# A change to a kernel

A Trainium2 kernel in raw Bass. Each change is traced through the code before it is run; then its result is given, and at the end why.

## The inputs

The reference program's inputs, by name, type and shape:

~~~text
x: float32 [4, 512, 512]
ctx_2048: float32 [4, 64, 512]
mask_BxS2_bk0: bool [4, 64]
L0_attn_Wq: float32 [2048, 512]
L0_attn_Wk: float32 [512, 512]
L0_attn_Wv: float32 [512, 512]
L0_attn_Wo: float32 [512, 2048]
L0_ffn_router_weight: float32 [8, 512]
L0_ffn_router_bias: float32 [8]
L0_ffn_gate_up_proj: float32 [8, 512, 1024]
L0_ffn_gate_up_proj_bias: float32 [8, 1024]
L0_ffn_down_proj: float32 [8, 512, 512]
L0_ffn_down_proj_bias: float32 [8, 512]
~~~

## The kernel

This version passes the check below. Parts that the changes do not touch are left out, as marked.

~~~python
from contextlib import ExitStack
import numpy as np
import concourse.bass as bass
from concourse import mybir
F32 = mybir.dt.float32
F32R = mybir.dt.float32r
U32 = mybir.dt.uint32
U8 = mybir.dt.uint8
I32 = mybir.dt.int32
BF16 = mybir.dt.bfloat16
ALU = mybir.AluOpType
ACT = mybir.ActivationFunctionType
AX = mybir.AxisListType
P = 128
B, L, D = 4, 512, 512
T = B * L
# ... lines 17 to 22 left out
E, I = 8, 512
IB = I // P
# ... lines 25 to 31 left out
PASSES = ((0, 0), (0, 1), (1, 0))
TILE = 256
NT = 2 * T // TILE + E - 1
REGIONS = E * T // TILE + NT
NX = NT - E
# ... lines 37 to 46 left out
def wait(eng, sem, value):
    if isinstance(value, int) and value <= 0:
        return
    eng.wait_ge(sem, value)
def ln_stats(nc, dve, s, norms):
# ... lines 52 to 57 left out
    for pre, t, src, stats, mv, var_eps in norms:
        k = t % 2
        dve.wait_ge(s[pre + "aggr_done"], t + 1)
        nc.vector.tensor_scalar(var_eps[:, k, 0:1], mv[:, k, 1:2], EPS, None, ALU.add).then_inc(s[pre + "eps_done"], 1)
        nc.vector.tensor_scalar(var_eps[:, k, 1:2], mv[:, k, 0:1], -1.0, None, ALU.mult).then_inc(s[pre + "eps_done"], 1)
def ln_norm(nc, pool, s, pre, t, src, dst, var_eps, half, rstd):
# ... lines 64 to 67 left out
    nc.gpsimd.tensor_scalar(dst, src, var_eps[:, k, 1:2], rstd[:, k:k + 1], ALU.add, ALU.mult).then_inc(s[pre + "norm_done"], 1)
def decoder_layer(nc, x, ctx, ctx_cols, mem_mask, wqkv, wo_rows, router_cols, router_b, gu_w, gu_b, down_w, down_b,
                  cos_t, sin_t, causal_t, ident_t, iota_t, out):
    stack = ExitStack()
    with stack:
# ... lines 73 to 144 left out
        def pe_scores(pe, n, m, h, kb):
            pe.wait_ge(s["k_lo_done"], 2 * m + 2)
            pe.wait_ge(s["q_lo_done"], 2 * m + 1 + (h >= 2))
            for k, blocks in enumerate(((3,), (2,), (1, 0))):
                wait(pe, s["masked_done"], 4 * n - (3, 2, 0)[k])
                for i in blocks:
                    cols = P * (i + 1) if i else 2 * P
                    at = 2 * P if i == 0 else 0
# ... lines 153 to 237 left out
        def act_split(dst, src, sem_):
            nc.scalar.activation(dst, src, ACT.Copy).then_inc(sem_, 1)
# ... lines 240 to 324 left out
        def dve_lo(dst, src, hi, sem_):
            nc.vector.tensor_tensor(dst, src, hi.bitcast(F32), ALU.subtract).then_inc(sem_, 1)
        def dve_masked(dve, n, hb):
            wait(dve, s["ptrans_done"], 3 * n - 6)
            for i in (3, 2, 1, 0):
# ... lines 330 to 333 left out
                at = 2 * P if i == 0 else 0
# ... lines 335 to 351 left out
        def dve_q_lo(dve, m, r, mb):
# ... lines 353 to 355 left out
            nc.vector.tensor_tensor(q_st[0:HD, c, :], rope[HD:P, (mb + r) % 2, :], q_st[HD:P, c, :].bitcast(F32), ALU.subtract).then_inc(s["q_lo_done"], 1)
# ... lines 357 to 359 left out
        def w1_lo(vec, eng, g, r):
            eng.wait_ge(s["w1_hi_done"], 3 * g + (2, 3, 1)[r])
            vec.tensor_tensor(w1[1][:, :, r * P:(r + 1) * P], w1_raw[:, :, r * P:(r + 1) * P],
                              w1[0][:, :, r * P:(r + 1) * P].bitcast(F32), ALU.subtract).then_inc(s["w1_lo_done"], 1)
# ... lines 364 to 371 left out
        def dve_oadd(dve, n, odd, pairs_before):
# ... lines 373 to 375 left out
            nc.vector.tensor_tensor(o_f[r:r + HD, :], O_BANK[0:HD, :], o_part, ALU.add).then_inc(s["oadd_done"], 1)
# ... lines 377 to 379 left out
        def dve_woacc(dve, m, b, t, src=WO_BANK):
            dve.wait_ge(s["wo_done"], 4 * m + t + 1)
            tile = x_res[:, b * QB + t, :]
            nc.vector.tensor_tensor(tile, src[:, :], tile, ALU.add).then_inc(s["wo_out_done"], 1)
# ... lines 384 to 427 left out
        def pool_rope(pool, m, r, mb):
            pool.wait_ge(s["rope_in"], 3 * m + r + 1)
            rows = HD if r == 0 else P
            nc.gpsimd.tensor_tensor(rot[0:rows, :], rot[0:rows, :], sin[0:rows, :], ALU.mult).then_inc(s["rot_sin"], 1)
            pool.wait_ge(s["rot_sin"], 3 * m + r + 1)
            nc.gpsimd.tensor_tensor(rope[0:rows, (mb + r) % 2, :], rope[0:rows, (mb + r) % 2, :], rot[0:rows, :], ALU.add).then_inc(s["rope_sum"], 1)
        def pool_norm(pool, n, hb):
            pool.wait_ge(s["recip_done"], n + 1)
            settled(pool)
            for i in (3, 2, 1, 0):
                row = probs[:, hb, P_AT[i]:P_AT[i] + (i + 1) * P]
                nc.gpsimd.tensor_scalar(row, row, row_inv[:, hb, i:i + 1], 0.0, ALU.mult, ALU.add).then_inc(s["pnorm_done"], 1)
        def pool_k_lo(pool, m, mb):
            pool.wait_ge(s["rope_hi"], 6 * m + 2)
            wait(pool, s["pnorm_done"], 16 * m - 8)
            for half_ in range(2):
                nc.gpsimd.tensor_tensor(k_lo[half_ * HD:(half_ + 1) * HD, mb, :], rope[0:HD, mb, :], k_hi[0:HD, mb, :].bitcast(F32),
                                        ALU.subtract).then_inc(s["k_lo_done"], 1)
# ... lines 446 to 469 left out
        def sp_w1(sp, g):
# ... lines 471 to 473 left out
            sp.dma_start(w1_raw[:, :, :], wqkv[bass.ds(g * P, P), :, :]).then_inc(s["w1_in"], 16)
        def sp_w2(sp, g):
# ... lines 476 to 478 left out
            sp.dma_start(w2_raw[:, :, :], wo_rows[bass.ds(g * P, P), :, :]).then_inc(s["w2_in"], 16)
# ... lines 480 to 620 left out
        def st(name, shape, dt=F32):
            return stack.enter_context(nc.sbuf_tensor(name, shape, dt))
        h_rows = nc.dram_tensor("h_rows", (T, ROW), F32, kind="Internal").ap()
        acc = nc.dram_tensor("acc", (T + TILE, D), F32, kind="Internal").ap()
        accr = acc[0:T, :].rearrange("(t p) d -> p t d", p=P)
        h_rowsr = h_rows.rearrange("(t p) d -> p t d", p=P)
        ctx_raw = st("ctx_raw", [P, B, D])
        ctx_hi = st("ctx_hi", [P, B, D], F32R)
        ctx_lo = st("ctx_lo", [P, B, D], F32R)
# ... lines 630 to 634 left out
        ln_t = st("ln_t", [P, 2, D])
        ln_h = st("ln_h", [P, H_BUFS, D])
# ... lines 637 to 668 left out
        at_row = st("at_row", [P, 2 * QB, P], F32R)
        at_lane = st("at_lane", [P, 2 * QB, P], F32R)
        slots = st("slots", [P, P], F32R)
        empty_id = st("empty_id", [P, NT, 2])
# ... lines 673 to 679 stand in the diff
        e_rows = st("e_rows", [P, E + 1])
        e_iota = st("e_iota", [P, E + 1])
        t_iota = st("t_iota", [P, NT])
        k_tile = st("k_tile", [P, E - 1])
# ... lines 684 to 692 left out
        tile_e = st("tile_e", [P, NX])
        tile_hot = st("tile_hot", [P, NT, E + 1])
# ... lines 695 to 698 left out
        gu_raw = st("gu_raw", [P, IB, DC, 2, P])
        dn_raw = st("dn_raw", [P, IB, D])
        gu = [st("gu_hi", [P, IB, DC, 2, P], F32R), st("gu_lo", [P, IB, DC, 2, P], F32R)]
        dn = [st("dn_hi", [P, IB, D], F32R), st("dn_lo", [P, IB, D], F32R)]
# ... lines 703 to 711 stand in the diff
        sh_mul = st("sh_mul", [P, 2, E])
        sh = st("sh", [P, 3, 2])
        gate = st("gate", [P, 2, TILE])
# ... lines 715 to 720 left out
            names2 += [pre + e for e in ("stat_done", "aggr_done", "eps_done", "rstd_done", "norm_done")]
        names2 += ["mem_in", "rw_in", "small_in", "ctx_hi_done", "ctx_lo_done", "ctx_t_in",
                   "mask_tab",
# ... lines 724 to 736 stand in the diff
        IDX_AT = P
        def pe_m_trans(pe, t):
            pe.wait_ge(z["m_norm_done"], t + 1)
# ... lines 740 to 776 left out
        def pe_rank(pe, q):
            if q == 0:
                pe.wait_ge(z["const_done"], CONSTS - 1)
            pe.wait_ge(z["sel_done"], q + 1)
            wait(pe, z["place_done"], 3 * q - 2)
# ... lines 782 to 784 left out
            for t in range(t0 + QB - 1):
                n = QB if t < t0 else t0 + QB - 1 - t
                last = nc.tensor.matmul(to[:, QB - n:QB, :], ones[:, :], chosen[:, t:t + 1, :].to_broadcast([P, n, E]),
                                        start=False, stop=(t == t0 + QB - 2))
            last.then_inc(z["rank_mm"], 1)
# ... lines 790 to 793 left out
        def pe_slots(pe, q):
            for n in range(2 * QB):
                pe.wait_ge(z["row_done"], q + 1)
                pe.wait_ge(z["lane_done"], 2 * QB * q + n + 1)
                last = nc.tensor.matmul(SLOTS[:, 0:P], at_row[:, n, :], at_lane[:, n, :], start=(q == 0 and n == 0),
# ... lines 799 to 809 stand in the diff
            act_split(slots[:, :], SLOTS[:, 0:P], z["slots_done"])
        def dve_first_tiles(dve):
            dve.wait_ge(z["const_done"], CONSTS - 1)
            nc.vector.tensor_tensor(tile_hot[:, 0:E, :], e_iota[:, :].unsqueeze(1).to_broadcast([P, E, E + 1]),
# ... lines 814 to 820 stand in the diff
            nc.vector.scalar_tensor_tensor(out=empty[:, lo:hi], in0=src, scalar=0.0, in1=empty_id[:, :, :].rearrange("p t h -> p (t h)")[:, lo:hi],
                                           op0=ALU.is_equal, op1=ALU.mult).then_inc(z["empty_done"], 1)
            dve.wait_ge(z["empty_done"], mm)
            nc.vector.scalar_tensor_tensor(out=idx[:, lo:hi], in0=src, scalar=-1.0, in1=empty[:, lo:hi],
                                           op0=ALU.add, op1=ALU.add).then_inc(z["idx_done"], 1)
        def act_ctx(act, b):
            act.wait_ge(z["mem_in"], 32)
            act_split(ctx_hi[:, b, :], ctx_raw[:, b, :], z["ctx_hi_done"])
        def pool_ctx(pool, b):
            pool.wait_ge(z["ctx_hi_done"], b + 1)
            nc.gpsimd.tensor_tensor(ctx_lo[:, b, :], ctx_raw[:, b, :], ctx_hi[:, b, :].bitcast(F32), ALU.subtract).then_inc(z["ctx_lo_done"], 1)
        def act_mt(act, t):
            act.wait_ge(z["mt_tr"], t + 1)
            wait(act, z["msc_done"], t)
            nc.scalar.activation(xt[:, :, :], M_TR[:, :].rearrange("p (c n) -> p c n", c=DC), ACT.Copy).then_inc(z["mt_done"], 1)
# ... lines 836 to 839 left out
        def act_at(act, t):
            act.wait_ge(z["at_tr"], t + 1)
            wait(act, z["read_done"], t)
            act_split(a_st[0:MEM, :], A_TR[0:MEM, 0:P], z["at_hi"])
        def act_ht(act, t):
            act.wait_ge(z["ht_tr"], t + 1)
            wait(act, z["log_done"], t - 1)
            nc.scalar.activation(ht[:, t % 2, :, :], H_TR[:, :].rearrange("p (c n) -> p c n", c=DC), ACT.Copy).then_inc(z["ht_done"], 1)
# ... lines 848 to 851 left out
        def dve_logits(dve, t):
            dve.wait_ge(z["log_done"], t + 1)
            wait(dve, z["topi_done"], t - 1)
            nc.vector.tensor_tensor(logits[:, t % 2, :], H_LOG[:, 0:E], rb[:, :], ALU.add).then_inc(z["l1"], 1)
        def dve_m_scores(dve, t):
# ... lines 857 to 859 left out
            nc.vector.tensor_tensor_reduce(out=m_sc[:, k, :], in0=M_SC[:, 0:MEM], in1=mask_add[:, b, :], scale=M_SCALE, scalar=NEG,
                                           op0=ALU.add, op1=ALU.max, accum_out=m_neg[:, k, 0:1]).then_inc(z["m1"], 1)
        def dve_m_neg(dve, t):
            k = t % 2
            dve.wait_ge(z["m1"], t + 1)
            nc.vector.tensor_scalar(m_neg[:, k, 1:2], m_neg[:, k, 0:1], -1.0, None, ALU.mult).then_inc(z["m3"], 1)
# ... lines 866 to 876 left out
        def dve_m_inv(dve, t):
            k = t % 2
            dve.wait_ge(z["msum_inv"], t + 1)
            nc.vector.tensor_tensor(m_inv[:, k, 1:2], m_inv[:, k, 0:1], valid[:, t // QB:t // QB + 1], ALU.mult).then_inc(z["m_inv_done"], 1)
        def dve_q_diff(dve, q):
            t0, t1 = q * QB, q * QB + QB
            dve.wait_ge(z["topi_done"], t1)
            nc.vector.tensor_tensor(g_exp[:, t0:t1, 0], top[:, t0:t1, 1], top[:, t0:t1, 0], ALU.subtract).then_inc(z["diff_done"], 1)
            nc.vector.tensor_copy(top_f[:, t0:t1, :], top_at[:, t0:t1, 0:2]).then_inc(z["diff_done"], 1)
        def dve_q_hot(dve, q):
# ... lines 887 to 890 left out
            nc.vector.tensor_tensor(one_hot[:, t0:t1, :, :].rearrange("p t j e -> p (t j) e"),
                                    top_f[:, t0:t1, :].rearrange("p t j -> p (t j)").unsqueeze(2).to_broadcast([P, 2 * QB, E]),
                                    iota[:, :].unsqueeze(1).to_broadcast([P, 2 * QB, E]), ALU.is_equal).then_inc(z["gate_step"], 1)
            dve.wait_ge(z["gexp_done"], q + 1)
            nc.vector.tensor_scalar(g_den[:, t0:t1], g_exp[:, t0:t1, 1], 1.0, None, ALU.add).then_inc(z["gate_step"], 1)
            dve.wait_ge(z["gate_step"], 5 * q + 1)
            nc.vector.tensor_tensor(chosen[:, t0:t1, :], one_hot[:, t0:t1, 0, :], one_hot[:, t0:t1, 1, :], ALU.add).then_inc(z["sel_done"], 1)
            dve.wait_ge(z["gate_step"], 5 * q + 2)
            nc.vector.reciprocal(g_w[:, t0:t1, 0], g_den[:, t0:t1]).then_inc(z["gate_step"], 1)
        def dve_q_share(dve, q):
            t0, t1 = q * QB, q * QB + QB
            dve.wait_ge(z["gate_step"], 5 * q + 3)
            nc.vector.tensor_tensor(g_w[:, t0:t1, 1], g_w[:, t0:t1, 0], g_exp[:, t0:t1, 1], ALU.mult).then_inc(z["gate_step"], 1)
            dve.wait_ge(z["gate_step"], 5 * q + 4)
            nc.vector.tensor_tensor(pick[:, t0:t1, :, :].rearrange("p t j e -> p (t j) e"),
                                    one_hot[:, t0:t1, :, :].rearrange("p t j e -> p (t j) e"),
                                    g_w[:, t0:t1, :].rearrange("p t j -> p (t j)").unsqueeze(2).to_broadcast([P, 2 * QB, E]), ALU.mult).then_inc(z["gate_step"], 1)
            dve.wait_ge(z["gate_step"], 5 * q + 5)
            nc.vector.tensor_tensor(share[:, t0:t1, :], pick[:, t0:t1, 0, :], pick[:, t0:t1, 1, :], ALU.add).then_inc(z["share_done"], 1)
        def dve_q_place(dve, q):
            t0, t1 = q * QB, q * QB + QB
            dve.wait_ge(z["rank_mm"], q + 1)
            nc.vector.tensor_tensor(place[:, :, :], RANK[:, 0:QB * E].rearrange("p (t e) -> p t e", t=QB),
                                    e_start[:, 0:E].unsqueeze(1).to_broadcast([P, QB, E]), ALU.add).then_inc(z["place_done"], 1)
            dve.wait_ge(z["place_done"], 3 * q + 1)
            for j in range(2):
                last = nc.vector.tensor_tensor(placed[:, :, j, :], one_hot[:, t0:t1, j, :], place[:, :, :], ALU.mult)
                last.then_inc(z["place_done"], 1)
            dve.wait_ge(z["place_done"], 3 * q + 3)
            with nc.allow_low_precision(reason="whole numbers below 2**15, summed in float32"):
                nc.vector.reduce_sum(pos[:, t0:t1, :].rearrange("p t j -> p (t j)"), placed[:, :, :, :].rearrange("p t j e -> p (t j) e"),
                                     AX.X).then_inc(z["pos_done"], 1)
        def dve_q_rows(dve, q):
            here = pos[:, q * QB:(q + 1) * QB, :].rearrange("p t j -> p (t j)")
            dve.wait_ge(z["pos_done"], 4 * q + 1)
            nc.vector.tensor_scalar(pos_hi[:, 0, :], here, 7, None, ALU.logical_shift_right).then_inc(z["pos_done"], 1)
            nc.vector.tensor_scalar(pos_hi[:, 1, :], here, P - 1, None, ALU.bitwise_and).then_inc(z["pos_done"], 1)
            dve.wait_ge(z["pos_done"], 4 * q + 3)
            wait(dve, z["lane_done"], 2 * QB * q)
            nc.vector.tensor_copy(pos_f[:, :, :], pos_hi[:, :, :]).then_inc(z["pos_done"], 1)
            dve.wait_ge(z["pos_done"], 4 * q + 4)
            wait(dve, z["slots_mm"], q)
            nc.vector.tensor_tensor(at_row[:, :, :], lane_iota[:, :].unsqueeze(1).to_broadcast([P, 2 * QB, P]),
                                    pos_f[:, 0, :].unsqueeze(2).to_broadcast([P, 2 * QB, P]), ALU.is_equal).then_inc(z["row_done"], 1)
        def pool_q_lanes(pool, q):
            pool.wait_ge(z["pos_done"], 4 * q + 4)
            wait(pool, z["slots_mm"], q)
            for n in range(2 * QB):
                t = q * QB + n // 2
                nc.gpsimd.tensor_scalar(at_lane[:, n, :], lane_iota[:, :], pos_f[:, 1, n:n + 1], tok_id[:, t:t + 1],
                                        ALU.is_equal, ALU.mult).then_inc(z["lane_done"], 1)
        def dve_q_lanes(dve, q):
            for n in range(2 * QB):
                t = q * QB + n // 2
                nc.vector.tensor_scalar(at_lane[:, n, :], lane_iota[:, :], pos_f[:, 1, n:n + 1], tok_id[:, t:t + 1],
                                        ALU.is_equal, ALU.mult).then_inc(z["lane_done"], 1)
        def dve_table(dve):
# ... lines 948 to 955 left out
            then(nc.vector.tensor_tensor(over[:, :, :], count[:, :].unsqueeze(2).to_broadcast([P, E1, X]),
                                         k_tile[:, :].unsqueeze(1).to_broadcast([P, E1, X]), ALU.is_gt))
            then(nc.vector.reduce_sum(n_tiles[:, :], over[:, :, :], AX.X))
            then(nc.vector.tensor_tensor(summed[:, :, :], n_tiles[:, :].unsqueeze(1).to_broadcast([P, E1, E1]), upto[:, :, :], ALU.mult))
            then(nc.vector.reduce_sum(tiles_to[:, :], summed[:, :, :], AX.X))
            nc.vector.tensor_tensor(tiles_from[:, :], tiles_to[:, :], n_tiles[:, :], ALU.subtract).then_inc(z["table"], 1)
            step[0] += 1
            then(nc.vector.tensor_tensor(passed[:, :, :], tiles_to[:, 0:E].unsqueeze(1).to_broadcast([P, NX, E]),
                                         t_iota[:, 0:NX].unsqueeze(2).to_broadcast([P, NX, E]), ALU.is_le))
            nc.vector.scalar_tensor_tensor(out=shift[:, :], in0=tiles_from[:, :], scalar=-float(TILE // P), in1=e_rows[:, :],
                                           op0=ALU.mult, op1=ALU.add).then_inc(z["table"], 1)
            step[0] += 1
            then(nc.vector.reduce_sum(tile_e[:, :], passed[:, :, :], AX.X))
            nc.vector.tensor_scalar(tile_w[:, :], tile_e[:, :], float(E - 1), None, ALU.min).then_inc(z["table_done"], 1)
            then(nc.vector.tensor_tensor(tile_hot[:, E:NT, :], e_iota[:, :].unsqueeze(1).to_broadcast([P, NX, E1]),
                                         tile_e[:, :].unsqueeze(2).to_broadcast([P, NX, E1]), ALU.is_equal))
            then(nc.vector.tensor_tensor(shifted[:, :, :], tile_hot[:, E:NT, :], shift[:, :].unsqueeze(1).to_broadcast([P, NX, E1]), ALU.mult))
            then(nc.vector.reduce_sum(tile_shift[:, :], shifted[:, :, :], AX.X))
            then(nc.vector.scalar_tensor_tensor(out=tile_row[:, :, 0], in0=t_iota[:, 0:NX], scalar=float(TILE // P), in1=tile_shift[:, :],
                                                op0=ALU.mult, op1=ALU.add))
# ... lines 976 to 982 stand in the diff
        def dve_x_mem(dve, t):
            dve.wait_ge(z["read_done"], t + 1)
            dve.wait_ge(z["m_inv_done"], t + 1)
            nc.vector.scalar_tensor_tensor(out=x_res[:, t, :], in0=A_OUT[:, :], scalar=m_inv[:, t % 2, 1:2], in1=x_res[:, t, :],
                                           op0=ALU.mult, op1=ALU.add).then_inc(z["x_mem"], 1)
        M_AT, EXP_AT, READ_AT, ADD_AT, H_AT, TOP_AT = range(1, 7)
        ROUNDS = TT + TOP_AT + 3
# ... lines 990 to 992 left out
        def on_q(step, k, after):
            q, r = divmod(k - (TOP_AT + QB - 1 + after), QB)
# ... lines 995 to 1003 left out
        def pool_first_lo(pool, n):
            u, half_ = divmod(n, 2)
            rows = slice(half_ * DC // 2, (half_ + 1) * DC // 2)
            pool.wait_ge(z["gu_hi_done"], u + 1)
            nc.gpsimd.tensor_tensor(gu[1][:, u, rows, :, :], gu_raw[:, u, rows, :, :], gu[0][:, u, rows, :, :].bitcast(F32),
                                    ALU.subtract).then_inc(z["gu_lo_first"], 1)
        def sp_gu(sp, e, u):
            tau, ib = divmod(u, IB)
            gu_split(sp, u - IB)
            sp.dma_start(gu_raw[:, ib, :, :, :], gu_w[bass.ds((e * IB + ib) * P, P), :, :, :]).then_inc(z[f"gu_in{ib}"], 16)
            if ib == 0:
# ... lines 1015 to 1023 stand in the diff
                for n in range(H_BUFS):
                    pool.wait_ge(z[f"h_in{n}"], 16 * TT // H_BUFS)
                pool.wait_ge(z["share_in"], 16 * B)
                pool.wait_ge(z["const_done"], CONSTS)
                pool.wait_ge(z["idx_done"], 1)
            if tau == E:
                pool.wait_ge(z["idx_done"], 2)
            wait(pool, z["xtr"], 2 * (tau - 1))
            wait(pool, z["shm_done"], tau - 1)
            for h in range(2):
                nc.gpsimd.indirect_dma_start(out=xg[:, k, h, :], out_offset=None, in_=h_rows,
                                             in_offset=bass.IndirectOffsetOnAxis(ap=idx[:, 2 * tau + h:2 * tau + h + 1], axis=0),
                                             bounds_check=T - 1, oob_is_err=False).then_inc(z[f"rows_in{k}"], 16)
        def pool_y(pool, tau):
# ... lines 1038 to 1044 stand in the diff
                                             in_=y[:, 2 * k + h, :], in_offset=None, compute_op=ALU.add).then_inc(z["y_add"], 16)
        def act_gu_hi(act, u):
            tau, ib = divmod(u, IB)
            act.wait_ge(z[f"gu_in{ib}"], 16 * (tau + 1))
            wait(act, z["gu_mm"], 2 * (u - IB + 1))
            act_split(gu[0][:, ib, :, :, :], gu_raw[:, ib, :, :, :], z["gu_hi_done"])
        def act_dn_hi(act, u):
            tau, ib = divmod(u, IB)
            act.wait_ge(z[f"dn_in{ib}"], 16 * (tau + 1))
            wait(act, z["dn_mm"], u - IB + 1)
            act_split(dn[0][:, ib, :], dn_raw[:, ib, :], z["dn_hi_done"])
        def dve_gu_lo(dve, u):
            ib = u % IB
            dve.wait_ge(z["gu_hi_done"], u + 1)
            dve_lo(gu[1][:, ib, :, :, :], gu_raw[:, ib, :, :, :], gu[0][:, ib, :, :, :], z["gu_lo_done"])
        def dve_dn_lo(dve, u):
            ib = u % IB
            dve.wait_ge(z["dn_hi_done"], u + 1)
            dve_lo(dn[1][:, ib, :], dn_raw[:, ib, :], dn[0][:, ib, :], z["dn_lo_done"])
        def dve_bias(dve, tau):
            k = tau % 2
            dve.wait_ge(z[f"b_in{k}"], 16 * (tau // 2 + 1))
            nc.vector.tensor_tensor(bias[:, k, :, :], bias_raw[:, k, :, :], bias_add[:, :, :], ALU.add).then_inc(z["bias_done"], 1)
        def dve_shares(dve, tau):
            k = tau % 2
            dve.wait_ge(z[f"rows_in{k}"], 32 * (tau // 2 + 1))
# ... lines 1071 to 1077 stand in the diff
            k = tau % 2
            pe.wait_ge(z[f"rows_in{k}"], 32 * (tau // 2 + 1))
            for half_ in range(2):
                wait(pe, z["xt_lo_done"], 2 * (tau - 1) + half_ + 1)
                for c in range(2):
                    for h in range(2):
                        at = (2 * c + h) * P
                        cc = 2 * half_ + c
                        last = nc.tensor.transpose(XT[half_][:, at:at + P], xg[:, k, h, cc * P:(cc + 1) * P], ident[:, :])
                last.then_inc(z["xtr"], 1)
        def act_rows(act, tau):
            k = tau % 2
            wait(act, z["gu_mm"], 2 * IB * (tau - 1))
            for half_ in range(2):
                act.wait_ge(z["xtr"], 2 * tau + half_ + 1)
                act_split(xts[0][:, k, 2 * half_:2 * half_ + 2, :], XT[half_][:, :].rearrange("p (c n) -> p c n", c=2), z["xt_hi_done"])
# ... lines 1094 to 1099 left out
        def pe_gu(pe, u):
            tau, ib = divmod(u, IB)
            k = tau % 2
            gu_split(pe, u)
            if ib == 0:
                pe.wait_ge(z["xt_lo_done"], 2 * tau + 2)
            wait(pe, z["up_done"], u - 2)
            for side in range(2):
                first = True
                for c in range(DC):
                    for sp_, mp in PASSES:
                        last = nc.tensor.matmul(GU_BANK[u % 3][:, side * TILE:(side + 1) * TILE], gu[sp_][:, ib, c, side, :], xts[mp][:, k, c, :],
                                                start=first, stop=(c == DC - 1 and (sp_, mp) == PASSES[-1]))
                        first = False
                last.then_inc(z["gu_mm"], 1)
        def pe_dn(pe, u):
            tau, ib = divmod(u, IB)
# ... lines 1117 to 1134 stand in the diff
        def dve_gu(dve, u):
            tau, ib = divmod(u, IB)
            k, w = tau % 2, u % 2
            if ib == 0:
                dve.wait_ge(z["bias_done"], tau + 1)
            dve.wait_ge(z["gu_mm"], 2 * u + 2)
            nc.vector.tensor_scalar(gate[:, w, :], GU_BANK[u % 3][:, 0:TILE], bias[:, k, ib, 0:1], LIMIT, ALU.add, ALU.min).then_inc(z["gate_done"], 1)
            wait(dve, z["al_done"], u - 1)
            nc.vector.tensor_scalar(up[:, w, :], GU_BANK[u % 3][:, TILE:2 * TILE], bias[:, k, ib, 1:2], LIMIT + 1.0, ALU.add, ALU.min).then_inc(z["up_done"], 1)
        def dve_act(dve, u):
            w = u % 2
            dve.wait_ge(z["sig_done"], u + 1)
            nc.vector.tensor_tensor(sig[:, w, :], sig[:, w, :], gate[:, w, :], ALU.mult).then_inc(z["glu_done"], 1)
            dve.wait_ge(z["glu_done"], u + 1)
            nc.vector.scalar_tensor_tensor(out=up[:, w, :], in0=up[:, w, :], scalar=1.0 - LIMIT, in1=sig[:, w, :],
                                           op0=ALU.max, op1=ALU.mult).then_inc(z["act_done"], 1)
# ... lines 1151 to 1154 left out
        def act_sigmoid(act, u):
            w = u % 2
            act.wait_ge(z["gate_done"], u + 1)
            wait(act, z["act_done"], u - 1)
            nc.scalar.activation(sig[:, w, :], gate[:, w, :], ACT.Sigmoid, scale=ALPHA).then_inc(z["sig_done"], 1)
        def act_hi(act, u):
            w = u % 2
            act.wait_ge(z["act_done"], u + 1)
            wait(act, z["dn_mm"], u - 1)
            act_split(act_st[0][:, w, :], up[:, w, :], z["ah_done"])
        def act_y(act, tau):
            k = tau % 2
            act.wait_ge(z["sh_done"], tau + 1)
            wait(act, z["y_add"], 32 * (tau - 1))
            for h in range(2):
                if h == 0:
                    act.wait_ge(z["y_first"], tau + 1)
                else:
                    act.wait_ge(z["dn_mm"], IB * (tau + 1))
                nc.scalar.activation(y[:, 2 * k + h, :], Y_BANK[(2 * tau + h) % 3][:, :], ACT.Copy, scale=sh[:, tau % 3, h:h + 1]).then_inc(z["ys_done"], 1)
        NU = NT * IB
        with nc.Block() as block:
            @block.sync
            def _(sp):
                ctx_tokens = ctx.rearrange("b m d -> m b d")
                sp.dma_start(ctx_t[:, :, :, :], ctx_cols).then_inc(z["ctx_t_in"], 16)
                sp.dma_start(mask_u8[:, :], mem_mask.rearrange("(o b) m -> o (b m)", o=1).partition_broadcast(P)).then_inc(z["small_in"], 16)
                sp.dma_start(rw[:, :, :], router_cols).then_inc(z["rw_in"], 16)
                for half_ in range(2):
# ... lines 1184 to 1192 stand in the diff
                def share_rows(q):
                    sp.wait_ge(z["share_done"], q + 1)
                    sp.dma_start(h_rowsr[:, q * QB:(q + 1) * QB, D:ROW], share[:, q * QB:(q + 1) * QB, :]).then_inc(z["share_in"], 16)
                for t in range(TT):
                    sp.wait_ge(z["h_norm_done"], t + 1)
                    sp.dma_start(h_rowsr[:, t, 0:D], ln_h[:, t % H_BUFS, :]).then_inc(z[f"h_in{t % H_BUFS}"], 16)
                    if t % QB == QB - 1:
                        b = t // QB
                        sp.dma_start(accr[:, b * QB:(b + 1) * QB, :], x_res[:, b * QB:(b + 1) * QB, :]).then_inc(z["acc_in"], 16)
# ... lines 1202 to 1216 left out
                sp.wait_ge(z["y_add"], 32 * NT)
                sp.dma_start(out.rearrange("b l d -> (b l) d"), acc[0:T, :]).then_inc(z["out_done"], 16)
                sp.wait_ge(z["out_done"], 16)
            @block.tensor
            def _(pe):
                for k in range(ROUNDS):
                    on(lambda t: pe_m_trans(pe, t), k, M_AT)
                    on(lambda t: pe_a_trans(pe, t), k, READ_AT)
                    on(lambda t: pe_h_trans(pe, t), k, H_AT)
                    on(lambda t: pe_m_scores(pe, t), k, M_AT)
                    on(lambda t: pe_read(pe, t), k, READ_AT)
                    on(lambda t: pe_logits(pe, t), k, H_AT)
# ... lines 1229 to 1239 left out
                for u in range(NU):
                    tau, ib = divmod(u, IB)
# ... lines 1242 to 1246 left out
                    if ib == IB - 1 and tau + 2 < NT:
                        pe_rows(pe, tau + 2)
            @block.scalar
            def _(act):
                for k in range(ROUNDS):
# ... lines 1252 to 1255 left out
                    on(lambda t: act_ht(act, t), k, H_AT)
                    on(lambda t: act_m_exp(act, t), k, EXP_AT)
                    if M_AT < k < M_AT + B:
                        act_ctx(act, k - M_AT)
                    on_q(lambda q: act_gate_exp(act, q), k, 0)
                    if TOP_AT < k <= TOP_AT + IB:
# ... lines 1262 to 1270 stand in the diff
                    tau, ib = divmod(u, IB)
                    act_sigmoid(act, u)
                    if u + IB < NU:
                        act_gu_hi(act, u + IB)
                    act_hi(act, u)
                    if u + 1 < NU:
                        act_dn_hi(act, u + 1)
                    if ib == 2 and tau + 1 < NT:
                        act_rows(act, tau + 1)
                    if ib == 1 and tau:
                        act_y(act, tau - 1)
                act_y(act, NT - 1)
            @block.vector
            def _(dve):
                for k in range(ROUNDS):
                    if k == 0:
                        nc.vector.memset(count[:, :], 0.0).then_inc(z["bias_add_done"], 1)
# ... lines 1288 to 1300 left out
                    if k == M_AT:
# ... lines 1302 to 1304 left out
                        nc.vector.tensor_scalar(mask_add[:, :, :], mask_f[:, :, :], -1.0, -MASKED / M_SCALE, ALU.add, ALU.mult).then_inc(z["mask_tab"], 1)
# ... lines 1306 to 1309 left out
                    if k == EXP_AT:
                        dve.wait_ge(z["small_in"], 48)
                        nc.vector.tensor_tensor(upto[:, :, :], e_iota[:, :].unsqueeze(1).to_broadcast([P, E + 1, E + 1]),
                                                e_iota[:, :].unsqueeze(2).to_broadcast([P, E + 1, E + 1]), ALU.is_le).then_inc(z["bias_add_done"], 1)
                    on(lambda t: dve_at(dve, t), k, READ_AT)
                    on(lambda t: dve_logits(dve, t), k, TOP_AT)
                    on(lambda t: dve_top(dve, t), k, TOP_AT)
                    on(lambda t: dve_top_at(dve, t), k, TOP_AT)
                    on_q(lambda q: dve_q_diff(dve, q), k, 0)
                    on(lambda t: dve_m_sum(dve, t), k, EXP_AT)
                    on_q(lambda q: dve_q_place(dve, q), k, 2)
# ... lines 1321 to 1335 stand in the diff
                    tau, ib = divmod(u, IB)
                    dve_gu(dve, u)
                    if u == 0:
                        dve_idx(dve, 2, 2 * E, 2 * NT, LATE_IDX[:, 0:2 * NX])
# ... lines 1340 to 1344 left out
                    if ib == 2 and tau + 1 < NT:
                        dve_rows(dve, tau + 1)
                        dve_shares(dve, tau + 1)
                    if ib == 3 and tau + 1 < NT:
# ... lines 1349 to 1367 stand in the diff
                    if k < TT:
                        wait(pool, z["mt_tr"], k - 1)
                        ln_norm(nc, pool, z, "m_", k, x_res[:, k, :], ln_t[:, k % 2, :], var_eps, half, rstd)
# ... lines 1371 to 1382 left out
                for tau in range(NT):
                    if tau + 2 < NT:
                        pool_rows(pool, tau + 2)
                    pool_y(pool, tau)
def _laid_out(inputs):
# ... lines 1388 to 1390 left out
    by_group = np.concatenate([w.reshape(GROUPS, -1, D) for w in (wq, wk, wv)], axis=1)
    return {
# ... lines 1393 to 1397 left out
        "wo_rows": wo.reshape(D, GROUPS, 2, P).transpose(1, 3, 2, 0).reshape(GROUPS * P, 2, D),
# ... lines 1399 to 1403 left out
        "down_bias": inputs["L0_ffn_down_proj_bias"],
    }
def _constants():
# ... lines 1407 to 1410 left out
    cos = np.cos(angle.astype(np.float64)).T[row].astype(np.float32)
    sin = (np.sin(angle.astype(np.float64)).T[row] * sign).astype(np.float32)
# ... lines 1413 to 1430 left out
~~~

## The check

Each version is built for the chip and then run in the instruction-level simulator with its race detector on. The run must end, and the outputs must be finite and agree with the reference within bounds. A version can fail by a data race, a semaphore race, a deadlock, NaN or inf, wrong values, a read of memory that it has not written, or a refusal by the build. The simulator fills memory that was never written with NaN and refuses most reads of bytes that still belong to an earlier tile.

## Change 1, to the kernel above

~~~diff
--- before.py
+++ after.py
@@ -673,7 +673,6 @@
         tile_row = st("tile_row", [P, NX, 2])
         row_hot = st("row_hot", [P, 2 * NT], F32R)
         empty = st("empty", [P, 2 * NT])
-        expert_row = st("expert_row", [P, 1])
         before_me = st("before_me", [P, P], BF16)
         ones = st("ones", [P, P], BF16)
         e_start = st("e_start", [P, E + 1])
@@ -703,9 +702,7 @@
         bias_raw = st("bias_raw", [P, 2, IB, 2])
         bias = st("bias", [P, 2, IB, 2])
         bias_add = st("bias_add", [P, IB, 2])
-        down_raw = st("down_raw", [P, D])
-        down_bias = st("down_bias", [P, D], F32R)
-        expert_hot = st("expert_hot", [P, NT], F32R)
+        down_bias = st("down_bias", [P, 2, D])
         idx = st("idx", [P, 2 * NT], U32)
         xg = st("xg", [P, 2, 2, ROW])
         xts = [st("xt_hi", [P, 2, DC, TILE], F32R), st("xt_lo", [P, 2, DC, TILE], F32R)]
@@ -724,13 +721,13 @@
                    "mt_tr", "mt_done", "msc_done", "m1", "m3", "mexp_done", "msum_inv", "m_inv_done", "at_tr", "at_hi", "at_lo",
                    "read_done", "x_mem", "ht_tr", "ht_done", "log_done", "l1", "top_done", "topi_done",
                    "const_done", "diff_done", "gexp_done", "gate_step", "sel_done", "share_done",
-                   "rank_mm", "down_in", "down_hi", "down_lo", "row_done", "lane_done", "slots_mm", "slots_done", "hot_first", "hot_done", "idx_mm", "empty_done", "idx_done", "place_done", "pos_done", "h_in0", "h_in1", "h_in2", "h_in3", "share_in", "acc_in",
+                   "rank_mm", "d_in0", "d_in1", "y_bias", "row_done", "lane_done", "slots_mm", "slots_done", "hot_first", "hot_done", "idx_mm", "empty_done", "idx_done", "place_done", "pos_done", "h_in0", "h_in1", "h_in2", "h_in3", "share_in", "acc_in",
                    "count_mm", "table", "table_done",
                    "gu_in0", "gu_in1", "gu_in2", "gu_in3", "dn_in0", "dn_in1", "dn_in2", "dn_in3", "b_in0", "b_in1", "rows_in0", "rows_in1",
                    "gu_hi_done", "gu_lo_first", "gu_lo_done", "dn_hi_done", "dn_lo_done", "bias_add_done", "bias_done", "shm_done", "sh_done",
                    "xtr", "xt_hi_done", "xt_lo_done", "gu_mm", "gate_done", "up_done", "sig_done", "glu_done", "act_done",
                    "ah_done", "al_done", "dn_mm", "y_first", "ys_done", "y_add", "out_done"]
-        CONSTS = 16
+        CONSTS = 13
         z = {name: sem("z_" + name) for name in names2}
         M_TR, M_SC, A_TR, A_OUT, H_TR, H_LOG, RANK, SLOTS = bank
         LATE_IDX = bank[5]
@@ -799,11 +796,11 @@
                                         stop=(q == B - 1 and n == 2 * QB - 1))
             last.then_inc(z["slots_mm"], 1)
         def pe_idx_first(pe):
-            pe.wait_ge(z["hot_first"], 3)
+            pe.wait_ge(z["hot_first"], 2)
             pe.wait_ge(z["slots_done"], 1)
             nc.tensor.matmul(SLOTS[:, IDX_AT:IDX_AT + 2 * E], slots[:, :], row_hot[:, 0:2 * E], start=True, stop=True).then_inc(z["idx_mm"], 1)
         def pe_idx_rest(pe):
-            pe.wait_ge(z["hot_done"], 2)
+            pe.wait_ge(z["hot_done"], 1)
             nc.tensor.matmul(LATE_IDX[:, 0:2 * NX], slots[:, :], row_hot[:, 2 * E:2 * NT], start=True, stop=True).then_inc(z["idx_mm"], 1)
         def act_slots(act):
             act.wait_ge(z["slots_mm"], B)
@@ -814,7 +811,6 @@
                                     t_iota[:, 0:E].unsqueeze(2).to_broadcast([P, E, E + 1]), ALU.is_equal).then_inc(z["hot_first"], 1)
             nc.vector.tensor_scalar(row_hot[:, 0:2 * E], first_row[:, :, :].rearrange("p e h -> p (e h)"), row_iota[:, 0:1], None,
                                     ALU.is_equal).then_inc(z["hot_first"], 1)
-            nc.vector.tensor_scalar(expert_hot[:, 0:E], t_iota[:, 0:E], expert_row[:, 0:1], None, ALU.is_equal).then_inc(z["hot_first"], 1)
         def dve_idx(dve, mm, lo, hi, src):
             dve.wait_ge(z["idx_mm"], mm)
             dve.wait_ge(z["const_done"], CONSTS)
@@ -976,7 +972,6 @@
             then(nc.vector.tensor_scalar(tile_row[:, :, 1], tile_row[:, :, 0], 1.0, None, ALU.add))
             nc.vector.tensor_scalar(row_hot[:, 2 * E:2 * NT], tile_row[:, :, :].rearrange("p t h -> p (t h)"), row_iota[:, 0:1], None,
                                     ALU.is_equal).then_inc(z["hot_done"], 1)
-            nc.vector.tensor_scalar(expert_hot[:, E:NT], tile_e[:, :], expert_row[:, 0:1], None, ALU.is_equal).then_inc(z["hot_done"], 1)
         def dve_at(dve, t):
             dve.wait_ge(z["at_hi"], t + 1)
             nc.vector.tensor_tensor(a_st[MEM:P, :], A_TR[0:MEM, 0:P], a_st[0:MEM, :].bitcast(F32), ALU.subtract).then_inc(z["at_lo"], 1)
@@ -1015,9 +1010,12 @@
                 wait(sp, z["bias_done"], tau - 1)
                 sp.dma_start(bias_raw[:, tau % 2, :, :], gu_b[bass.ds(e, 1), :].rearrange("o (q p s) -> p (o q) s", p=P, s=2)).then_inc(z[f"b_in{tau % 2}"], 16)
         def sp_dn(sp, e, u):
-            ib = u % IB
+            tau, ib = divmod(u, IB)
             wait(sp, z["dn_lo_done"], u - IB + 1)
             sp.dma_start(dn_raw[:, ib, :], down_w.rearrange("e i h -> (e i) h")[bass.ds(e * I + ib * P, P), :]).then_inc(z[f"dn_in{ib}"], 16)
+            if ib == 0:
+                wait(sp, z["y_bias"], 2 * (tau - 1))
+                sp.dma_start(down_bias[:, tau % 2, :], down_b[bass.ds(e, 1), :].partition_broadcast(P)).then_inc(z[f"d_in{tau % 2}"], 16)
         def pool_rows(pool, tau):
             k = tau % 2
             if tau == 0:
@@ -1038,7 +1036,12 @@
             k = tau % 2
             if tau == 0:
                 pool.wait_ge(z["acc_in"], 16 * B)
-            pool.wait_ge(z["ys_done"], 2 * tau + 2)
+            pool.wait_ge(z[f"d_in{k}"], 16 * (tau // 2 + 1))
+            for h in range(2):
+                pool.wait_ge(z["ys_done"], 2 * tau + h + 1)
+                nc.gpsimd.scalar_tensor_tensor(out=y[:, 2 * k + h, :], in0=down_bias[:, k, :], scalar=sh[:, tau % 3, h:h + 1],
+                                               in1=y[:, 2 * k + h, :], op0=ALU.mult, op1=ALU.add).then_inc(z["y_bias"], 1)
+            pool.wait_ge(z["y_bias"], 2 * tau + 2)
             wait(pool, z["y_add"], 32 * tau)
             for h in range(2):
                 nc.gpsimd.indirect_dma_start(out=acc, out_offset=bass.IndirectOffsetOnAxis(ap=idx[:, 2 * tau + h:2 * tau + h + 1], axis=0),
@@ -1071,7 +1074,7 @@
             nc.vector.tensor_tensor(sh_mul[:, :, :], xg[:, k, :, D:D + E], tile_hot[:, tau:tau + 1, 0:E].to_broadcast([P, 2, E]),
                                     ALU.mult).then_inc(z["shm_done"], 1)
             dve.wait_ge(z["shm_done"], tau + 1)
-            wait(dve, z["ys_done"], 2 * (tau - 2))
+            wait(dve, z["y_bias"], 2 * (tau - 2))
             nc.vector.reduce_sum(sh[:, tau % 3, :], sh_mul[:, :, :], AX.X).then_inc(z["sh_done"], 1)
         GU_BANK, Y_BANK, XT = bank[0:3], bank[3:6], bank[6:8]
         def pe_rows(pe, tau):
@@ -1117,18 +1120,15 @@
             k, w = tau % 2, u % 2
             pe.wait_ge(z["al_done"], u + 1)
             pe.wait_ge(z["dn_lo_done"], u + 1)
-            if u == 0:
-                pe.wait_ge(z["down_lo"], 1)
             for h in range(2):
                 n = 2 * tau + h
                 if ib == 0:
                     if n == 2:
                         pe.wait_ge(z["idx_done"], 2)
                     wait(pe, z["ys_done"], n - 2)
-                    nc.tensor.matmul(Y_BANK[n % 3][:, :], expert_hot[:, tau:tau + 1].to_broadcast([P, P]), down_bias[:, :], start=True, stop=False)
                 for sp_, mp in PASSES:
                     last = nc.tensor.matmul(Y_BANK[n % 3][:, :], act_st[sp_][:, w, h * P:(h + 1) * P], dn[mp][:, ib, :],
-                                            start=False, stop=(ib == IB - 1 and (sp_, mp) == PASSES[-1]))
+                                            start=(ib == 0 and (sp_, mp) == PASSES[0]), stop=(ib == IB - 1 and (sp_, mp) == PASSES[-1]))
                 if h == 0 and ib == IB - 1:
                     last.then_inc(z["y_first"], 1)
             last.then_inc(z["dn_mm"], 1)
@@ -1184,9 +1184,6 @@
                     sp.dma_start(ctx_raw[half_ * MEM:(half_ + 1) * MEM, :, :], ctx_tokens).then_inc(z["mem_in"], 16)
                 sp.dma_start(rb[:, :], router_b.rearrange("(o e) -> o e", o=1).partition_broadcast(P)).then_inc(z["small_in"], 16)
                 sp.dma_start(iota[:, :], iota_t).then_inc(z["small_in"], 16)
-                sp.wait_ge(z["const_done"], 1)
-                for at in (0, 32):
-                    sp.dma_start(down_raw[at:at + E, :], down_b).then_inc(z["down_in"], 16)
                 for u in range(IB):
                     sp_gu(sp, 0, u)
                     sp_dn(sp, 0, u)
@@ -1262,9 +1259,6 @@
                         act_gu_hi(act, k - TOP_AT - 1)
                     if k == TOP_AT + IB + 1:
                         act_dn_hi(act, 0)
-                    if k == H_AT:
-                        act.wait_ge(z["down_in"], 32)
-                        act_split(down_bias[:, :], down_raw[:, :], z["down_hi"])
                 act_slots(act)
                 act_rows(act, 0)
                 for u in range(NU):
@@ -1321,15 +1315,11 @@
                     on_q(lambda q: dve_q_rows(dve, q), k, 2)
                     on_q(lambda q: dve_q_lanes(dve, q) if q >= B // 2 else None, k, 2)
                     on(lambda t: dve_m_inv(dve, t), k, EXP_AT)
-                    if k == TOP_AT:
-                        dve.wait_ge(z["down_hi"], 1)
-                        nc.vector.tensor_tensor(down_bias[32:2 * 32, :], down_raw[32:2 * 32, :], down_bias[32:2 * 32, :].bitcast(F32),
-                                                ALU.subtract).then_inc(z["down_lo"], 1)
                 dve_idx(dve, 1, 0, 2 * E, SLOTS[:, IDX_AT:IDX_AT + 2 * E])
                 dve.wait_ge(z["bias_add_done"], 4)
                 dve_bias(dve, 0)
                 dve_rows(dve, 0)
-                dve.wait_ge(z["hot_first"], 3)
+                dve.wait_ge(z["hot_first"], 2)
                 dve_shares(dve, 0)
                 dve_table(dve)
                 for u in range(NU):
@@ -1349,19 +1339,15 @@
                         dve_bias(dve, tau + 1)
             @block.gpsimd
             def _(pool):
-                nc.gpsimd.memset(down_raw[:, :], 0.0).then_inc(z["const_done"], 1)
                 for view, steps, base, by_row in ((tok_id[:, :], [[P, TT]], 1, 1), (e_start[:, :], [[T, E + 1]], 0, 0), (e_rows[:, :], [[T // P, E + 1]], TILE // P, 0),
                                                    (first_row[:, :, :], [[T // P, E], [1, TILE // P]], 0, 0),
                                                    (e_iota[:, :], [[1, E + 1]], 0, 0), (t_iota[:, :], [[1, NT]], 0, 0), (k_tile[:, :], [[TILE, E - 1]], TILE, 0),
                                                    (row_iota[:, :], [[0, 1]], 0, 1), (lane_iota[:, :], [[1, P]], 0, 0),
-                                                   (empty_id[:, :, :], [[0, NT], [P, 2]], T + 1, 1), (expert_row[:, :], [[0, 1]], 0, 1)):
+                                                   (empty_id[:, :, :], [[0, NT], [P, 2]], T + 1, 1)):
                     nc.gpsimd.iota(view, steps, base=base, channel_multiplier=by_row,
                                    allow_small_or_imprecise_dtypes=True).then_inc(z["const_done"], 1)
-                pool.wait_ge(z["const_done"], 12)
-                nc.gpsimd.tensor_scalar(expert_row[32:2 * 32, :], expert_row[32:2 * 32, :], -32.0, None, ALU.add).then_inc(z["const_done"], 1)
-                pool.wait_ge(z["const_done"], 13)
                 nc.gpsimd.memset(ones[:, :], 1.0).then_inc(z["const_done"], 1)
-                pool.wait_ge(z["const_done"], 14)
+                pool.wait_ge(z["const_done"], 11)
                 nc.gpsimd.affine_select(before_me[:, :], ones[:, :], [[1, P]], ALU.is_gt, 0.0, base=0, channel_multiplier=-1).then_inc(z["const_done"], 1)
                 nc.gpsimd.memset(xg[:, :, :, :], 0.0).then_inc(z["const_done"], 1)
                 for k in range(ROUNDS):
~~~

### Trace

1. The diff, in order.
- `expert_row` is removed. `down_raw`, `down_bias [P, D]` and `expert_hot` are replaced by `down_bias [P, 2, D]` F32.
- Semaphores `down_in`, `down_hi`, `down_lo` are replaced by `d_in0`, `d_in1`, `y_bias`. `CONSTS` goes 16 to 13.
- `pe_idx_first` waits 2, `pe_idx_rest` waits 1. Both `expert_hot` instructions go.
- `sp_dn` gains a `down_bias` load at `ib == 0`.
- `pool_y` gains two `scalar_tensor_tensor` on `y`, with waits.
- `dve_shares` waits `y_bias` instead of `ys_done`.
- `pe_dn` loses the bias matmul, and `start` moves to the first pass of `ib == 0`.
- The old load, split and subtraction of the bias go from SP, ACT and DVE. Pool's setup loses a memset, an iota and a `tensor_scalar`.

2. Constants. The Pool list now has tok_id, e_start, e_rows, first_row, e_iota, t_iota, k_tile, row_iota, lane_iota, empty_id: 10 increments. `ones` makes 11, `affine_select` 12, the `xg` memset 13. `wait_ge(z["const_done"], 11)` therefore covers `ones` before `before_me` reads it. The removed waits at 12 and 13 guarded only the `expert_row` edit and its successor; `ones` has no input. `CONSTS - 1 = 12` covers every iota and `before_me`.

3. Hot counts. `dve_first_tiles` increments `hot_first` for `tile_hot` and `row_hot`: 2. PE and DVE wait for 2. `dve_table` increments `hot_done` once, for `row_hot[:, 2E:]`, and PE waits for 1. The counts agree.

4. Space and names. Two D-wide rows (4096 bytes) are replaced by `[P, 2, D]` F32, also 4096 bytes, and the small tensors shrink the total. Three semaphore names go and three come. No printed line still reads `expert_hot`, `expert_row` or `down_raw`.

5. PSUM. At `ib == 0` the first pass of each `h` has `start=True`: `(ib == 0 and (sp_, mp) == PASSES[0])`. It covers 512 columns and 128 partitions, the whole bank, so its clear and overwrite serve the later 11 matmuls. Groups h=0 and h=1 use banks `n % 3`, which differ. For n=0,1,2 the banks are 3,4,5; `LATE_IDX` is bank 5, and n=2 still waits for `idx_done` 2. For n=3, `ys_done` 1 says bank 3 was read. The dropped `down_lo` wait guarded only the removed operand.

6. Values. Before, ACT scaled (product + bias) by `sh`. Now ACT gives product·sh and Pool adds bias·sh with `op0=mult, op1=add`. The sum is the same, and plain F32 is kept.

7. Operands. Pool's new instruction reads `down_bias`, `sh` and `y`, all F32 in SBUF with a `[P, 1]` scalar. No PSUM is touched, and GpSimd may not touch PSUM. The Trainium skill does not say whether this opcode exists on Pool; nothing printed forbids it. The DMA source is `down_b[ds(e,1), :]`, shape [1, D], broadcast as the mask's [1, N] view is, landing in [P, D].

8. First write of `down_bias`. Slot 0 is loaded by `sp_dn(sp, 0, 0)`, and Pool waits for `d_in0` 16. Slot 1 is for tau=1, `d_in1` 16. For tau=2, `wait(sp, z["y_bias"], 2)` means both Pool reads of slot 0 ended, and those followed `d_in0` 16. Loads on one semaphore are never in flight together. For the last tile, NT=23, tau=22: SP waits for 42, which is tiles 0 to 20; Pool waits for `d_in0` 16·12=192, matching twelve even tiles.

9. `y`. For tau=0, Pool waits for `ys_done` 1 then 2 before each in-place update, then for `y_bias` 2 before the DMA. That completion wait is what gives the DMA settled bytes. ACT rewrites the slot at tau=2 after `y_add` 32, both adds of tile 0. At tau=1 Pool already waits for `y_add` 32.

10. `sh` has three slots. The write at tau=3 waits for `y_bias` 2, so Pool's reads of tile 0 are over; those reads came after `ys_done`, so ACT's are too. Pool's read of `sh` after DVE's write is ordered through ACT's `sh_done` wait and `ys_done`. No access is left open.

11. Can the new SP wait close a cycle? At tau=2, `sp_dn(.., 8)` waits for `y_bias` 2. That needs `act_y(0)`, which ACT runs at u=5, after `act_gu_hi(act, 9)` in the same iteration. `act_gu_hi(9)` waits for `gu_in1` 48, the load of `sp_gu(.., 9)`. If SP issued `sp_gu(9)` only after `sp_dn(8)`, this would be a cycle. If the four `sp_gu` of a tile, or a skewed gu, go first, it is none. The startup loop alternates `sp_gu` and `sp_dn`, but at tau=0 the new wait is skipped. The steady loop of SP lies in left out lines 1202 to 1216, so its order cannot be read. ACT consumes gu(u+4) beside dn(u+1), which would suit a loop that runs gu ahead. The suspicion stays open.

12. Other engines in that wait. `pool_y(0)` follows `pool_rows(2)`, which needs `xtr` 2 and `shm_done` 1, both from tile 0. `dve_shares(3)` at tile 2, ib 2 waits for `y_bias` 2, reachable since `act_y(0)` lies in tile 1. At the end SP waits for `y_add` 32·NT, which counts two adds per tile, unchanged. These raise no cycle.

13. Weighing. Every count, slot and operand printed closes. The riskiest new access is the reload of `down_bias[:, tau % 2, :]`, closed against its readers by `wait(sp, z["y_bias"], 2 * (tau - 1))`. The same line is the one possible fault: a hang at tau=2 if SP's unseen loop alternates strictly. The printed lines do not establish that order, so the forecast is a pass with deadlock as the serious rival.

Verdict before the run: it passes the check (chance of passing: 62 in 100).

### Result

The version was refused by the build.

~~~text
ValueError: I-24521: Engine Pool is invalid for TensorScalarPtr instruction. Must be DVE. A scalar_tensor_tensor runs only on the Vector engine (DVE), and the compiler refuses the program. Use nc.vector.scalar_tensor_tensor
  line 1414, in kernel: decoder_layer(nc, *args, out)
  line 1340, in decoder_layer: @block.gpsimd
  line 1372, in _: pool_y(pool, tau)
  line 1042, in pool_y: nc.gpsimd.scalar_tensor_tensor(out=y[:, 2 * k + h, :], in0=down_bias[:, k, :], scalar=sh[:, tau % 3, h:h + 1],
~~~

## Trying a fix

The build rejects `nc.gpsimd.scalar_tensor_tensor` in `pool_y`: as TensorScalarPtr on Pool it must run on DVE. The change set this off by adding bias times share there; step 7 left the opcode open. All other printed `scalar_tensor_tensor` calls are on `nc.vector`. The repair needs operations Pool already runs. With the scale removed from ACT, Pool can add `down_bias` by `tensor_tensor`, then multiply by `sh` by `tensor_scalar`, in place and without scratch. Four increments per tile turn the `y_bias` targets into multiples of four. Step 11's suspicion goes too: at `ib == IB - 1` the existing wait for `dn_lo_done` 4·tau needs `act_dn_hi(4·tau - 1)`, which ACT reaches after `act_y(tau - 2)`; DVE would need new placement around left-out lines.

~~~diff
--- before.py
+++ after.py
@@ -1014,6 +1014,6 @@
             wait(sp, z["dn_lo_done"], u - IB + 1)
             sp.dma_start(dn_raw[:, ib, :], down_w.rearrange("e i h -> (e i) h")[bass.ds(e * I + ib * P, P), :]).then_inc(z[f"dn_in{ib}"], 16)
-            if ib == 0:
-                wait(sp, z["y_bias"], 2 * (tau - 1))
+            if ib == IB - 1:
+                wait(sp, z["y_bias"], 4 * (tau - 1))
                 sp.dma_start(down_bias[:, tau % 2, :], down_b[bass.ds(e, 1), :].partition_broadcast(P)).then_inc(z[f"d_in{tau % 2}"], 16)
         def pool_rows(pool, tau):
@@ -1040,7 +1040,10 @@
             for h in range(2):
                 pool.wait_ge(z["ys_done"], 2 * tau + h + 1)
-                nc.gpsimd.scalar_tensor_tensor(out=y[:, 2 * k + h, :], in0=down_bias[:, k, :], scalar=sh[:, tau % 3, h:h + 1],
-                                               in1=y[:, 2 * k + h, :], op0=ALU.mult, op1=ALU.add).then_inc(z["y_bias"], 1)
-            pool.wait_ge(z["y_bias"], 2 * tau + 2)
+                nc.gpsimd.tensor_tensor(y[:, 2 * k + h, :], y[:, 2 * k + h, :], down_bias[:, k, :], ALU.add).then_inc(z["y_bias"], 1)
+            pool.wait_ge(z["y_bias"], 4 * tau + 2)
+            for h in range(2):
+                nc.gpsimd.tensor_scalar(y[:, 2 * k + h, :], y[:, 2 * k + h, :], sh[:, tau % 3, h:h + 1], 0.0,
+                                        ALU.mult, ALU.add).then_inc(z["y_bias"], 1)
+            pool.wait_ge(z["y_bias"], 4 * tau + 4)
             wait(pool, z["y_add"], 32 * tau)
             for h in range(2):
@@ -1075,5 +1078,5 @@
                                     ALU.mult).then_inc(z["shm_done"], 1)
             dve.wait_ge(z["shm_done"], tau + 1)
-            wait(dve, z["y_bias"], 2 * (tau - 2))
+            wait(dve, z["y_bias"], 4 * (tau - 2))
             nc.vector.reduce_sum(sh[:, tau % 3, :], sh_mul[:, :, :], AX.X).then_inc(z["sh_done"], 1)
         GU_BANK, Y_BANK, XT = bank[0:3], bank[3:6], bank[6:8]
@@ -1172,5 +1175,5 @@
                 else:
                     act.wait_ge(z["dn_mm"], IB * (tau + 1))
-                nc.scalar.activation(y[:, 2 * k + h, :], Y_BANK[(2 * tau + h) % 3][:, :], ACT.Copy, scale=sh[:, tau % 3, h:h + 1]).then_inc(z["ys_done"], 1)
+                nc.scalar.activation(y[:, 2 * k + h, :], Y_BANK[(2 * tau + h) % 3][:, :], ACT.Copy).then_inc(z["ys_done"], 1)
         NU = NT * IB
         with nc.Block() as block:
~~~

Both Pool forms already stand in the kernel, in `pool_rope` and `pool_norm`, so the refusal should go. The value is again (product + bias) times share. Waits for `y_bias` at 4·tau + 2 and 4·tau + 4 order the two passes and the scatter, and all three consumers use the new count. No tile or semaphore is added. The remaining risk is a fault hidden behind the refusal, in the bias load or an order resting on left-out lines. Chance of passing: 83 in 100.

The patched version passed the check.

The run confirms that the check accepts Pool's add and multiply in place of the refused call; the patched version was not run on a chip. The patch cures the fault. It gives up ACT's scaling and the early reload at `ib == 0`. No run tested that move alone, nor showed step 11's hang. "turn the `y_bias` targets into multiples of four" is false of Pool's middle wait, 4·tau + 2.

## Why change 1 failed

The rule that decides the case is that each engine accepts only certain opcodes, and this one belongs to the Vector engine alone. It comes from the build's message, and the printed calls agree with it. Before the change Pool had no arithmetic on `y`: PE put the bias into `Y_BANK` with a matmul, ACT scaled the sum, and `pool_y` issued only the scatter.

On a chip. The build refuses this version, so no program exists and nothing reaches a chip.

The trace in hindsight. Step 7 went wrong. It said "nothing printed forbids it" and passed on, taking the opcode as legal on Pool because it found no rule against it. It checked memory space, dtype and the `[P, 1]` scalar, but it left the pair of engine and opcode unresolved. The printed calls in `dve_idx`, `dve_table`, `dve_x_mem` and `dve_act`, all through `nc.vector`, would have strengthened the doubt, though the rule itself stands only in the message. Step 13 carried the error on: it said that every operand printed closes and called the reload wait "the one possible fault", so the doubt of step 7 was dropped from the forecast.

Step 11 left a possible hang open at tau=2. The refused build never got that far, and the patched version moves the load and its wait to `ib == IB - 1`, so neither result settles it. The counts recomputed in steps 2, 3, 5, 8, 9 and 10 hold for the version traced; the patched version doubles the counts of `y_bias`.

To carry over. When a change issues an instruction through an engine that never issues it elsewhere in the kernel, check that the engine accepts that opcode before tracing its semaphores; `scalar_tensor_tensor` is refused on Pool.
